# A change to a kernel

A Trainium2 kernel in raw Bass. Each change is traced through the code before it is run; then its result is given, and at the end why.

## The inputs

The reference program's inputs, by name, type and shape:

~~~text
x: float32 [3125, 128]
src: int32 [103125]
dst: int32 [103125]
edge_attr_64: float32 [103125, 64]
L0_gnn_W1: float32 [128, 128]
L0_gnn_b1: float32 [128]
L0_gnn_W2: float32 [128, 128]
L0_gnn_b2: float32 [128]
L1_gnn_W_in: float32 [128, 128]
L1_gnn_b_in: float32 [128]
L1_gnn_W_out: float32 [128, 128]
L1_gnn_b_out: float32 [128]
L1_gnn_w_ih: float32 [384, 256]
L1_gnn_w_hh: float32 [384, 128]
L1_gnn_b_ih: float32 [384]
L1_gnn_b_hh: float32 [384]
L2_gnn_u: float32 [64, 64]
L2_gnn_w1: float32 [256, 256]
L2_gnn_b1: float32 [256]
L2_gnn_w2: float32 [256, 256]
L2_gnn_b2: float32 [256]
L2_gnn_w3: float32 [256, 128]
L2_gnn_b3: float32 [128]
L3_gnn_Ws0: float32 [128, 256]
L3_gnn_Wn0: float32 [128, 256]
L3_gnn_b0: float32 [256]
L3_gnn_Ws1: float32 [256, 128]
L3_gnn_Wn1: float32 [256, 128]
L3_gnn_b1: float32 [128]
~~~

## The kernel

This version passes the check below. Parts that the changes do not touch are left out, as marked.

~~~python
from contextlib import ExitStack
import concourse.bass as bass
from concourse import mybir
F32 = mybir.dt.float32
F32R = mybir.dt.float32r
BF16 = mybir.dt.bfloat16
FP16 = mybir.dt.float16
U8 = mybir.dt.uint8
I32 = mybir.dt.int32
ALU = mybir.AluOpType
ACT = mybir.ActivationFunctionType
AX = mybir.AxisListType
N = 3125
E = 103125
D = 128
DE = 64
LO, HI = 125, 25
# ... lines 18 to 25 left out
QL = 126
NQ = 5
Q_AT = (0, QL, 2 * QL, 3 * QL, NBK + 1 - QL)
# ... lines 29 to 44 left out
NP = CH * NC
# ... lines 46 to 51 left out
INDEX_BANKS = ((0, QL), (QL, NS))
# ... lines 53 to 57 left out
FLAG_FROM = 13
# ... lines 59 to 62 left out
assert LO * HI == N and HI % 2 == 1 and PAIRED + LO == N and EPP * LO == E and GP * GE == EPP and NBK * BW == N and Q_AT[3] + QL >= Q_AT[4] and Q_AT[4] % 2 == 0 and QL % 2 == 0 and NE * EW == N and NGP * EB - 3 == NE
def gnn_program(nc, x, src, dst, edge_attr, p, out):
    with ExitStack() as ctx:
# ... lines 66 to 72 left out
        eaT = sb("eaT", [D, NP], F32)
        rowb = sb("rowb", [D, NP], F32)
        wa = sb("wa", [D, HI * D], F32)
        wb = sb("wb", [D, HI * D], F32)
# ... lines 77 to 87 left out
        mean_w = sb("mean_w", [D, 1], F32)
        cols = sb("cols", [D, 32], F32)
# ... lines 90 to 105 left out
        bank = [ctx.enter_context(nc.psum_tensor(f"bank{i}", [128, 512], F32)) for i in range(8)]
# ... lines 107 to 110 left out
        before = free[:, 0:GP * NS * 2].bitcast(BF16).rearrange("p (g b) -> p g b", g=GP)
# ... lines 112 to 118 left out
        picked = free_all[:QL, at_free + 20000:at_free + 20000 + NQ * QL * 4].bitcast(F32)
        first_edge = free_all[:QL, at_free + 23000:at_free + 23000 + NQ * 4].bitcast(F32)
        lists_i = wa[:QL, 0:NQ * 2 * SLOTS].bitcast(I32)
        list_at = 1800
        half_i = eaT[:QL, list_at - 2 * SLOTS:list_at - SLOTS].bitcast(I32)
        src_odd = eaT[:QL, list_at - SLOTS:list_at]
        hi_i = eaT[:QL, list_at:list_at + SLOTS].bitcast(I32)
        dst_25 = eaT[:QL, list_at + SLOTS:list_at + 2 * SLOTS]
        list_bf = eaT[:QL, list_at + 2 * SLOTS:list_at + 4 * SLOTS].bitcast(BF16).rearrange("p (q k s) -> p q k s", q=2, k=2)
        edge_at = list_at + 4 * SLOTS
        starts_f = eaT[0:1, edge_at:edge_at + NE + 1]
        ends_f = eaT[0:1, edge_at + 128:edge_at + 128 + NE + 1]
# ... lines 131 to 160 left out
        one_bf = wb[:, 6 * TE * DE:6 * TE * DE + 1].bitcast(BF16)[:, 0:1]
        upper = [a[:, :].bitcast(BF16).rearrange("p (w h) -> p w h", h=2) for a in oh_dst_row]
        ea_in = [a[:, r * TE * DE:(r + 1) * TE * DE].rearrange("p (j f) -> p j f", j=TE)
                 for a, n in ((wb, 6), (rowb[:, 2 * nd:], RE - 6)) for r in range(n)]
# ... lines 165 to 170 left out
        l2w1a = wl3[0:DE, 256:512]
        l2w1b = wl3[DE:2 * DE, 256 + D:512]
        l2w1u = wl3[0:DE, 512:768]
        l2w3 = wl3[:, 768:1024].rearrange("p (k n) -> p k n", k=2)
        l2w2 = wl1[:, 3 * D:7 * D].rearrange("p (k n) -> p k n", k=2)
        ws0, wn0 = wl3[:, 0:256], wl3[:, 256:512]
        ws1 = wl3[:, 512:768].rearrange("p (k n) -> p k n", k=2)
        wn1 = wl3[:, 768:1024].rearrange("p (k n) -> p k n", k=2)
        def late(h, a, n):
            return counts_all[:, h, RAW_AT + 4 * a:RAW_AT + 4 * (a + n)].bitcast(F32)
        bias_w = late(22, 0, 2 * D).rearrange("p (k n) -> p k n", k=2)
        BIAS_AT, PARTS = 96, 3
        bias_rows = slice(BIAS_AT, BIAS_AT + 2 * PARTS)
        bias_f = eaT[bias_rows, 0:3 * D]
        bias_part = wb[bias_rows, 14 * D:17 * D].bitcast(BF16)[:, 0:3 * D]
        bias_bf = wl1[bias_rows, 0:3 * D].bitcast(BF16)[:, 0:3 * D]
        has_edges = eaT[bias_rows, :].bitcast(BF16)[:, 0:NP]
        edge_rows = eaT[bias_rows, :].bitcast(BF16)[:, NP:2 * NP]
        raw_ih = counts_all[:, 19:22, RAW_AT:RAW_AT + 8 * D].bitcast(F32)
        raw_hh = counts_all[:, 19:22, RAW_AT + 8 * D:RAW_AT + 12 * D].bitcast(F32)
        raw = [late(18, 0, D), late(18, D, D)] + [late(19 + w // 2, w % 2 * D, D) for w in range(6)] + [late(19 + g, 2 * D, D) for g in range(3)]
        C_B1, C_B2, C_BIH, C_BHH, C_L2B1, C_L2B2, C_L2B3, C_L3B0, C_L3B1, C_U, C_L2BU = \
            0, 1, 2, 5, 8, 10, 12, 13, 15, 16, 17
        C_BR, C_BZ, C_EPS = 19, 20, 21
        C_BN, C_BF, FOLD_AT = 28, 29, 400
        C_BIN, C_BOUT, C_MIN, C_MOUT, C_MID, C_LOW = 22, 23, 24, 25, 26, 27
        one_hot = stage[:, 0:NP]
        node_no = stage[:, NP:2 * NP]
        g_rows = tmp[:LO, 0, 0:2 * D]
# ... lines 200 to 202 left out
        g_bad = small[:, 6:7]
# ... lines 204 to 206 left out
        g_flag_lists = small[0:1, 4:5].bitcast(I32)
        g_odd = small[:, 5:6]
        g_flag_odd = small[0:1, 7:8].bitcast(I32)
        s = {n: sem(n) for n in (
            "edges_in x_in w_in const_made starts_made idx_made pool_w dve_w "
            "slots_clean list_made list_t list_kept lo_hot key_hot dst_hot unit_made unit_kept ea_made ea_kept deg_in deg_out "
# ... lines 213 to 217 left out
            "flag_lists a_table_made a_key_made a_hot a_used a_kept out_again bias_split ea_twice fold_made fold_kept masks_made l2_b1 l2_b2 bu_made flag_part flag_made "
# ... lines 219 to 302 left out
        def z_group(i, k):
# ... lines 304 to 309 left out
            return wb[:LO, o:o + n * D].rearrange("p (h f) -> p h f", h=n)
# ... lines 311 to 342 left out
        def l2_hidden(st, c, m):
            return tmp[:, 2 * (c % 2) + m, :] if st else wb[:, chunk(2 * (c % 2) + m)]
# ... lines 345 to 358 left out
        def flag_of_lists(eng):
            eng.wait_ge(s["flag_lists"], 2)
            return eng.value_load(g_flag_lists, min_val=0, max_val=1)
# ... lines 362 to 396 left out
        def general_one_hots(dve, k, taken, keep, again=None):
            step = 16 if isinstance(GENERAL[k][0], str) else 32
            with dve.If(taken):
# ... lines 400 to 414 left out
                if again is not None:
                    again()
        def general_products(pe, k, taken, after, again=None):
# ... lines 418 to 431 left out
            with pe.If(taken) if taken is not None else ExitStack():
# ... lines 433 to 440 left out
                if again is not None:
# ... lines 442 to 446 left out
        def _(sp):
# ... lines 448 to 455 left out
            def destinations(e):
                if e == QL // BW + 1:
# ... lines 458 to 479 left out
            sp.wait_ge(s["ea_kept"], -(-sent // (EW * EB)))
            sp.dma_start(deg_row[:, 0:sent], eaT[DE:DE + 1, 0:sent]).then_inc(s["deg_out"], 16)
# ... lines 482 to 486 left out
            with sp.If(flag_of_lists(sp)):
                sp.wait_ge(s["a_kept"], 1)
                sp.dma_start(deg_d.rearrange("(a n) -> a n", a=1), eaT[DE:DE + 1, :]).then_inc(s["deg_again"], 16)
                sp.wait_ge(s["deg_again"], 16)
                degrees_to_tiles(s["deg_again"])
            sp.wait_ge(s["fold_kept"], 3)
            sp.wait_ge(s["bias_split"], 4)
            sp.dma_start(gate_w_d, gate_w).then_inc(s["ws_out"], 16)
            sp.dma_start(eaT[DE:2 * DE, :], eaT[0:DE, :]).then_inc(s["ea_twice"], 16)
# ... lines 496 to 503 left out
            with sp.If(flag_of_odd(sp)):
                sp.wait_ge(s["gates_done"], 4 * NC)
                sp.dma_start(eaT[DE:2 * DE, :], eaT[0:DE, :]).then_inc(s["ea_twice"], 16)
# ... lines 507 to 516 left out
            with sp.If(flag_of(sp)):
                sp.wait_ge(s["g_redo"], R_NODES + 8)
                for k, (g, n) in enumerate(GROUPS):
                    sp.dma_start(rows_of_out(k), wb[:LO, g * D:(g + n) * D]).then_inc(s["out_again"], 16)
                sp.wait_ge(s["out_again"], 16 * NGR)
        @block.gpsimd
        def _(pool):
# ... lines 524 to 532 left out
            nc.gpsimd.memset(mean_w[:, :], 1.0 / D).then_inc(s["const_made"], 1)
            nc.gpsimd.memset(cols[:, C_EPS:C_EPS + 1], EPS).then_inc(s["const_made"], 1)
            nc.gpsimd.memset(g_bad, 0.0)
            nc.gpsimd.memset(ones_bf, 1.0).then_inc(s["const_made"], 1)
            nc.gpsimd.memset(eaT[:, N:NP], 0.0).then_inc(s["pad_made"], 1)
# ... lines 538 to 541 left out
            for a, n in ((0, NQ - 1), (NQ - 1, 1)):
                nc.gpsimd.iota(key_base[:, a:a + n], pattern=[[-QL * BK, n]], base=-Q_AT[a] * BK, channel_multiplier=-BK,
                               allow_small_or_imprecise_dtypes=True)
                nc.gpsimd.iota(past_block[:, a:a + n], pattern=[[QL * BW, n]], base=Q_AT[a] * BW + BW, channel_multiplier=BW,
                               allow_small_or_imprecise_dtypes=True)
                nc.gpsimd.iota(past_two[:, a:a + n], pattern=[[QL * BW, n]], base=Q_AT[a] * BW + 2, channel_multiplier=BW,
# ... lines 548 to 551 left out
            nc.gpsimd.affine_select(out=past_two[:, NQ - 1:NQ], in_=past_two[:, NQ - 1:NQ], compare_op=ALU.is_gt, fill=-1.0, base=last_at - Q_AT[NQ - 1],
# ... lines 553 to 556 left out
            for q in range(NQ):
                pool.wait_ge(s["idx_made"], q + 1)
                for k, ids in enumerate((dst, src)):
                    nc.gpsimd.indirect_dma_start(lists_i[:, (2 * q + k) * SLOTS:(2 * q + k + 1) * SLOTS], None, ids.rearrange("(e a) -> e a", a=1),
                                                 bass.IndirectOffsetOnAxis(list_idx[:QL, q:q + 1], 0)).then_inc(list_in[q], 16)
# ... lines 562 to 564 left out
            for k, c in enumerate((C_BIN, C_BOUT)):
                a = BIAS_AT + PARTS * k
                last = nc.gpsimd.tensor_copy(bias_w[:, k, a:a + PARTS], cols[:, c:c + 1].to_broadcast([D, PARTS]))
# ... lines 568 to 581 left out
        def _(act):
            def col_load(c, ap, n):
                act.dma_start(cols[0:ap.shape[0] // n, c:c + n], ap.rearrange("(k p) -> p k", k=n)).then_inc(s["w_in"], 16)
# ... lines 585 to 597 left out
            act.dma_start(cols[0:DE, C_U:C_U + 1], p["L2_gnn_u"][0:1, :].rearrange("a f -> f a")).then_inc(s["w_in"], 16)
# ... lines 599 to 603 left out
            nc.scalar.activation(small[:, 10:11], mean_w[:, :], ACT.Copy)
            def keep_lists(q):
                a, b = Q_AT[q], Q_AT[q] + QL
                turned = [bank[7][:, :].bitcast(BF16)[:, k * 256:(k + 1) * 256].rearrange("p (j c) -> p j c", j=2) for k in range(2)]
                act.wait_ge(s["list_t"], 2 * q + 2)
                nc.scalar.activation(lo_list[:, a:b, :], turned[0].rearrange("p j c -> p c j")[:, 0:QL, :], ACT.Copy).then_inc(s["list_kept"], 1)
                for m, (j, w) in enumerate(PARTS_KEY):
                    last = nc.scalar.activation(key_list[:, a // 2:b // 2, m, :],
                                                turned[1][:, j, 0:QL].rearrange("p (b j) -> p b j", j=2), ACT.Copy, bias=-float(HI * w))
                if q == NQ - 1:
                    for m in range(2):
                        last = nc.scalar.activation(key_last[:, :, m, :], turned[1][:, 1, last_at - a:QL].rearrange("p (b j) -> p b j", j=2),
                                                    ACT.Copy, bias=-float(HI * m))
                last.then_inc(s["list_kept"], 1)
            def odd_list(e):
                if e == QL // BW + 1:
# ... lines 620 to 628 left out
            def keep_edges(g):
                ne = len(edge_blocks(g))
                act.wait_ge(s["apart_made"], g + 1)
                nc.scalar.activation(eaT[0:DE + 1, EB * g * EW:(EB * g + ne) * EW], bank[5 + g % 2][0:DE + 1, FOLDED_AT:FOLDED_AT + ne * EW], ACT.Copy).then_inc(s["ea_kept"], 1)
# ... lines 633 to 641 left out
            def keep_fold(i):
                if i < 3:
# ... lines 644 to 646 left out
                    if i == 2:
                        nc.scalar.activation(cols[:, C_BF:C_BF + 3], bank[7][:, FOLD_AT:FOLD_AT + 3], ACT.Copy).then_inc(s["fold_kept"], 1)
# ... lines 649 to 651 left out
                if i == 3:
                    nc.scalar.activation(bias_f, bank[7][bias_rows, 0:3 * D], ACT.Copy).then_inc(s["bias_kept"], 1)
                else:
                    g, n = ((0, 4), (4, 2))[i - 4]
                    nc.scalar.activation(wl1[:, (3 + g) * D:(3 + g + n) * D], bank[7][:, 0:n * D], ACT.Copy).then_inc(s["fold_kept"], 1)
# ... lines 657 to 682 left out
            nc.scalar.activation(small[:, 0:1], mean_w[:, :], ACT.Sqrt)
# ... lines 684 to 712 left out
            def deviations(i, part):
                n = n_place(i, part)
                act.wait_ge(s["norm_var"], parts_until(i, part))
                nc.scalar.activation(n["sd"], n["var"], ACT.Sqrt, bias=cols[:LO, C_EPS:C_EPS + 1], scale=1.0 / D).then_inc(s["norm_sd"], 1)
# ... lines 717 to 746 left out
            def hidden_state(c, done):
                nc.scalar.activation(wa[:, chunk(c)], wb[:, chunk(c)], ACT.Relu, bias=cols[:, C_B1:C_B1 + 1]).then_inc(s[done], 1)
# ... lines 749 to 778 left out
            with act.If(taken):
                act.wait_ge(s["g_redo"], R_TILES + 4)
                nc.scalar.activation(n_whole("sd")[:, 0:20], n_whole("var")[:, 0:20], ACT.Sqrt, bias=cols[:LO, C_EPS:C_EPS + 1], scale=1.0 / D).then_inc(s["g_redo"], 1)
# ... lines 782 to 801 left out
            nc.scalar.activation(small[:, 1:2], mean_w[:, :], ACT.Sigmoid)
            for c in range(NC):
# ... lines 804 to 806 left out
                nc.scalar.activation(gate_place(c, 0), bank[0][:, 0:CH], ACT.Sigmoid, bias=cols[:, C_BR:C_BR + 1]).then_inc(s["gate_r"], 1)
                act.wait_ge(s["gates_done"], 4 * c + 2)
                nc.scalar.activation(gate_place(c, 1), bank[1][:, 0:CH], ACT.Sigmoid, bias=cols[:, C_BZ:C_BZ + 1], scale=-1.0).then_inc(s["gate_z"], 1)
# ... lines 810 to 814 left out
                nc.scalar.activation(gate_place(c, 3), gate_place(c, 2), ACT.Tanh, bias=cols[:, C_BN:C_BN + 1]).then_inc(s["gate_n"], 1)
                if c == 5:
                    deviations(1, 0)
            def hidden(st, c):
# ... lines 819 to 822 left out
                for m in range(2):
                    last = nc.scalar.activation(l2_hidden(st, c, m), bank[2 * st + m][:, 0:CH], ACT.Identity, bias=cols[:, bcol + m:bcol + m + 1])
# ... lines 825 to 830 left out
            nc.scalar.activation(small[:, 0:1], mean_w[:, :], ACT.Sqrt)
# ... lines 832 to 860 left out
            for c in range(NC):
                act.wait_ge(s["l3_h"], c + 1)
                for m in range(2):
                    last = nc.scalar.activation((wb, eaT)[m][:, chunk(c)], bank[2 * (c % 2) + m][:, 0:CH], ACT.Relu,
                                                bias=cols[:, C_L3B0 + m:C_L3B0 + m + 1])
# ... lines 866 to 881 left out
            with act.If(taken):
                act.wait_ge(s["g_redo"], R_NODES + 4)
                nc.scalar.activation(n_whole("sd"), n_whole("var"), ACT.Sqrt, bias=cols[:LO, C_EPS:C_EPS + 1], scale=1.0 / D).then_inc(s["g_redo"], 1)
        @block.vector
        def _(dve):
# ... lines 887 to 890 left out
            nc.vector.tensor_scalar(last_dst, g_last, 0.5, 1.0 / BW, ALU.add, ALU.mult).then_inc(s["dve_w"], 1)
            dve.wait_ge(s["dve_w"], landed.next())
            def compare(q0, q1):
                for g in range(GP):
                    nc.vector.tensor_scalar(before[:, g, q0:q1], block_no[:, q0:q1], last_dst[:, g:g + 1], None, ALU.is_gt).then_inc(s["before_made"], 1)
            def list_starts(q):
                b, at_q = (0, 0) if q == 0 else (1, Q_AT[q] - QL)
                nc.vector.scalar_tensor_tensor(picked[:, q * QL:(q + 1) * QL], bank[b][:QL, at_q:at_q + QL], float(GE), ident[:QL, :QL],
                                               ALU.mult, ALU.mult, accum_out=first_edge[:, q:q + 1]).then_inc(s["dve_w"], 1)
                dve.wait_ge(s["dve_w"], landed.next())
                nc.vector.tensor_scalar(list_idx[:QL, q:q + 1], first_edge[:, q:q + 1], float(E - SLOTS), None, ALU.min).then_inc(s["idx_made"], 1)
            def edge_starts(b):
# ... lines 903 to 905 left out
                nc.vector.tensor_scalar(starts_f[:, e0:e1], bank[b][0:1, first:q1 - q0:BW], float(GE), float(E - ECAP), ALU.mult, ALU.min).then_inc(s["dve_w"], 1)
# ... lines 907 to 910 left out
            def make_lists(q):
# ... lines 912 to 914 left out
                nc.vector.tensor_scalar(half_i, l_src, -0.5, 0.5, ALU.add, ALU.mult).then_inc(s["dve_w"], 1)
                nc.vector.tensor_scalar(hi_i, l_src, 0.5 - LO, 0.5 / LO, ALU.add, ALU.mult).then_inc(s["dve_w"], 1)
                nc.vector.tensor_scalar(dst_25, l_dst, float(HI), key_base[:QL, q:q + 1], ALU.mult, ALU.add).then_inc(s["dve_w"], 1)
# ... lines 918 to 921 left out
                nc.vector.scalar_tensor_tensor(dst_25, hi_i, 2.0, dst_25, ALU.mult, ALU.add).then_inc(s["dve_w"], 1)
# ... lines 923 to 927 left out
                nc.vector.scalar_tensor_tensor(src_odd, half_i, -2.0, l_src, ALU.mult, ALU.add).then_inc(s["dve_w"], 1)
                nc.vector.scalar_tensor_tensor(list_bf[:, q % 2, 0, :], hi_i, -float(LO), half_i, ALU.mult, ALU.add).then_inc(s["list_made"], 1)
# ... lines 930 to 938 left out
            nc.vector.tensor_tensor(unsorted, dst_i, dst_next, ALU.is_gt).then_inc(s["dve_w"], 1)
            dve.wait_ge(s["dve_w"], landed.n + 1)
            nc.vector.tensor_reduce(g_bad[:LO, :], unsorted, AX.X, ALU.max).then_inc(s["dve_w"], 1)
# ... lines 942 to 951 left out
            nc.vector.scalar_tensor_tensor(spans[:, 1:NE + 1], ends_f[:, 1:NE + 1], float(GE), starts_f[:, 0:NE], ALU.mult, ALU.subtract).then_inc(s["dve_w"], 1)
# ... lines 953 to 958 left out
            nc.vector.scalar_tensor_tensor(g_bad[0:1, :], g_most[0:1, :], float(ECAP), g_bad[0:1, :], ALU.is_gt, ALU.max).then_inc(s["dve_w"], 1)
            landed.next()
            for g in range(NGP):
                r, n = g % 2, blocks_of(g)
                b0 = g * GB
                dve.wait_ge(s["list_kept"], 2 * min((b0 + n - 1) // QL, NQ - 1) + 2)
# ... lines 965 to 983 left out
                if g == NQ:
                    nc.vector.tensor_tensor(crowded[:QL, :], lists_i.rearrange("p (q s) -> p q s", q=NQ)[:, :, SLOTS - 1], past_block[:QL, :],
                                            ALU.is_lt).then_inc(s["dve_w"], 1)
                    dve.wait_ge(s["dve_w"], landed.next())
                    nc.vector.scalar_tensor_tensor(crowded[:QL, :], list_idx[:QL, :], float(E - SLOTS), crowded[:QL, :], ALU.is_ge, ALU.is_lt).then_inc(s["dve_w"], 1)
                    dve.wait_ge(s["dve_w"], landed.next())
                    nc.vector.tensor_tensor(past_two[:QL, :], lists_i.rearrange("p (q s) -> p q s", q=NQ)[:, :, D], past_two[:QL, :],
                                            ALU.is_lt).then_inc(s["dve_w"], 1)
                    dve.wait_ge(s["dve_w"], landed.next())
                    nc.vector.tensor_tensor(crowded[:QL, :], crowded[:QL, :], past_two[:QL, :], ALU.max).then_inc(s["dve_w"], 1)
                    dve.wait_ge(s["dve_w"], landed.next())
# ... lines 995 to 1003 stand in the diff
                if g >= 2:
                    dve.wait_ge(s["ea_made"], EB * (g - 1))
                r0 = es[0] % RD
                nc.vector.scalar_tensor_tensor(oh_dst[r][:, 0:ne * TE, :],
                                               dst_e[:, r0:r0 + ne, :].rearrange("p e (j a) -> p (e j) a", a=1).to_broadcast([128, ne * TE, EW]), -float(EB * g * EW),
                                               iota_w[:, 0:ne * TE, :],
                                               ALU.add, ALU.is_equal).then_inc(s["dst_hot"], 1)
            bad_lists = flag_of_lists(dve)
            dve.wait_ge(s["ea_made"], NE)
            dve.wait_ge(s["unit_made"], NU)
# ... lines 1014 to 1019 left out
            general_one_hots(dve, 0, bad_lists, lambda c: nc.vector.tensor_copy(eaT[0:DE + 1, chunk(c)], bank[c][0:DE + 1, 0:CH]))
# ... lines 1021 to 1028 left out
            nc.vector.tensor_scalar(g_most[:LO, :], g_most[:LO, :], 120.0, None, ALU.is_gt).then_inc(s["dve_w"], 1)
            landed.next()
            dve.wait_ge(s["dve_w"], landed.next())
            nc.vector.tensor_tensor(g_any[:QL, :], g_most[:QL, :], g_bad[:QL, :], ALU.max).then_inc(s["flag_part"], 1)
            dve.wait_ge(s["sqrt_made"], 1)
            nc.vector.tensor_tensor(dis_col[:, :], dis_col[:, :], dis_tmp[:, :], ALU.mult).then_inc(s["dve_w"], 1)
# ... lines 1035 to 1037 left out
            def scaled_nodes(*groups):
                for g, n in [GROUPS[k] for k in groups]:
                    nc.vector.tensor_tensor(xn[:, g:g + n, :], xn[:, g:g + n, :],
                                            dis_col[:, g:g + n].rearrange("p (h a) -> p h a", a=1).to_broadcast([LO, n, D]),
                                            ALU.mult).then_inc(s["nodes_made"], 1)
            def low_nodes(*groups):
                for i in groups:
                    g, n = GROUPS[i]
                    dve.wait_ge(s["f_hi_made"], i + 1)
                    nc.vector.tensor_tensor(f_lo[:, g:g + n, :], xn[:, g:g + n, :], f_hi[:, g:g + n, :].bitcast(F32),
                                            ALU.subtract).then_inc(s["f_lo_made"], 1)
            scaled_nodes(0)
            dve.wait_ge(s["flag_made"], 1)
            nc.vector.tensor_scalar(g_flag, bank[3][0:1, 0:1], 0.0, None, ALU.is_gt).then_inc(s["flag_made"], 1)
# ... lines 1052 to 1061 left out
            nc.vector.tensor_tensor(dis_rest, dis_col[:, :], dis_part[:, 0, :], ALU.subtract).then_inc(s["dis_split"], 1)
            dve.wait_ge(s["dis_split"], 2)
            nc.vector.tensor_copy(dis_part[:, 1, :], dis_rest).then_inc(s["dis_split"], 1)
            dve.wait_ge(s["dis_split"], 3)
            nc.vector.tensor_tensor(dis_part[:, 2, :], dis_rest, dis_part[:, 1, :], ALU.subtract).then_inc(s["dis_split"], 1)
            dve.wait_ge(s["unit_kept"], NU)
            dve.wait_ge(s["pad_made"], 2)
            conv(0, 0, 0, 0)
            low_nodes(0, 1)
            scaled_nodes(2, 3)
            low_nodes(2)
            conv(0, 0, 0, 2)
            low_nodes(3)
            scaled_nodes(4)
# ... lines 1076 to 1082 stand in the diff
                nc.vector.tensor_reduce(cols[:, C_MID:C_MID + 1], ident[:, BIAS_AT:BIAS_AT + 2 * PARTS].rearrange("p (k n) -> p k n", k=2)[:, :, 1:3], AX.XY, ALU.add)
# ... lines 1084 to 1095 stand in the diff
                    if squared:
                        nc.vector.tensor_tensor(rowb[:, chunk(c)], rowb[:, chunk(c)], rowb[:, chunk(c)], ALU.mult).then_inc(s["rowb_sq"], 1)
                        dve.wait_ge(s["rowb_sq"], c + 1)
                    dve.wait_ge(s["set_d_used"], pair * 6 + (24 * q + 3 * off + 3 + 2))
                    kept = dest(c) if callable(dest) else dest[:, chunk(c)]
                    nc.vector.tensor_tensor(kept, bank[off][:, 0:CH], rowb[:, chunk(c)], ALU.mult).then_inc(s["sum_kept"], 1)
                def body(pair, last):
                    for h in range(2):
                        if first_last or h or not isinstance(pair, int) or pair:
                            conv(q, pair, h, 4)
                        ahead = not (last and h == 1)
                        if ahead:
                            conv(q, pair, h + 1, 0)
                        elif then is not None:
                            conv(then, 0, 0, 0)
                        if early is not None:
# ... lines 1112 to 1115 left out
                        if more is not None:
# ... lines 1117 to 1125 left out
            def lower_halves(i, groups=range(NGR)):
                for k in groups:
                    g, n = GROUPS[k]
                    dve.wait_ge(s["f_hi_made"], i * NGR + k + 1)
                    nc.vector.tensor_tensor(f_lo[:, g:g + n, :], bank[4 + k % 4][:LO, 0:n * D].rearrange("p (h f) -> p h f", h=n),
                                            f_hi[:, g:g + n, :].bitcast(F32), ALU.subtract).then_inc(s["f_lo_made"], 1)
# ... lines 1132 to 1140 left out
            def variances(i, part):
# ... lines 1142 to 1144 left out
                nc.vector.tensor_tensor(n["gap"], even, odd, ALU.subtract)
# ... lines 1146 to 1148 left out
                nc.vector.tensor_tensor(n["gap"], n["gap"], n["gap"], ALU.mult).then_inc(s["dve_w"], 1)
                dve.wait_ge(s["dve_w"], landed.next())
                nc.vector.scalar_tensor_tensor(n["var"], n["gap"], D / 4.0, n["var"], ALU.mult, ALU.add).then_inc(s["norm_var"], 1)
            def scales(i, part):
# ... lines 1153 to 1156 left out
                nc.vector.scalar_tensor_tensor(n["shift"], n["sum"], -0.5, n["scale"], ALU.mult, ALU.mult).then_inc(s["norm_scale"], 1)
            def scaled(i, k):
# ... lines 1159 to 1164 left out
                for h in range(n):
                    last = nc.vector.tensor_scalar(z_group(i, k)[:, h, :], bank[NORM_BANK[i][k]][:LO, h * D:(h + 1) * D],
                                                   p["scale"][:, o + h:o + h + 1], p["shift"][:, o + h:o + h + 1], ALU.mult, ALU.add)
# ... lines 1168 to 1172 left out
            def low_part(i, q, k):
                g, n = GROUPS[k]
                dve.wait_ge(s["f_hi_made"], q * NGR + k + 1)
                nc.vector.tensor_tensor(f_lo[:, g:g + n, :], z_group(i, k), f_hi[:, g:g + n, :].bitcast(F32), ALU.subtract).then_inc(s["f_lo_made"], 1)
            def sum_times_factor(k, dest, again=None):
                general_one_hots(dve, k, taken,
                                 lambda c: nc.vector.tensor_tensor(dest[:, chunk(c)], bank[c][:, 0:CH], rowb[:, chunk(c)], ALU.mult), again)
            def compared(j):
# ... lines 1181 to 1186 left out
                if g is not None:
# ... lines 1188 to 1203 left out
            def all_looked():
# ... lines 1205 to 1213 left out
                nc.vector.tensor_scalar(g_flag_odd, bank[2][0:1, 0:1], 0.0, None, ALU.is_gt).then_inc(s["flag_odd"], 1)
            nc.vector.memset(unlike, 0.0).then_inc(s["dve_w"], 1)
            landed.next()
            nc.vector.tensor_copy(corner, counts[:, HI - 1, PAIRED:N]).then_inc(s["corner_made"], 1)
            dve.wait_ge(s["dve_w"], landed.n)
            def state_times_factor(c, kept, done):
                dve.wait_ge(s[kept], c + 1)
                nc.vector.tensor_tensor(wa[:, chunk(c)], wa[:, chunk(c)], rowb[:, chunk(c)], ALU.mult).then_inc(s[done], 1)
            def states_again():
                nc.vector.tensor_copy(set_buffer(0, 0), counts[:, SETS[0][0]:sum(SETS[0]), chunk(0)])
                for c in range(NC - 1):
                    state_times_factor(c, "fm_again", "fm_again_f")
            def early_states(c):
                look(0, c)
# ... lines 1228 to 1235 stand in the diff
                    state_times_factor(c - 1, "fm_kept", "fm_more")
            flags = []
            neighbour_sum(0, wb, then=1, unrolled=True, early=early_states)
            taken = flags[0]
            dve.wait_ge(s["sum_kept"], NC)
            sum_times_factor(1, wb, states_again)
            lower_halves(1, (0, 1))
            state_times_factor(NC - 1, "fm_kept", "fm_more")
            lower_halves(1, (2, 3))
            conv(1, 0, 0, 2)
            lower_halves(1, (4, 5, 6))
            def with_input(c):
                return nc.vector.scalar_tensor_tensor(wa[:, chunk(c)], wb[:, chunk(c)], cols[:, C_B2:C_B2 + 1], xT[:, chunk(c)], ALU.add, ALU.add)
            def general_with_input(c):
                nc.vector.tensor_tensor(wb[:, chunk(c)], bank[c][:, 0:CH], rowb[:, chunk(c)], ALU.mult).then_inc(s["g_redo"], 1)
# ... lines 1251 to 1267 left out
            def input_added(c):
                nc.vector.scalar_tensor_tensor(wa[:, chunk(c)], tmp[:, 2, :], cols[:, C_B2:C_B2 + 1], xT[:, chunk(c)], ALU.add, ALU.add).then_inc(s["y_made"], 1)
            neighbour_sum(1, lambda c: tmp[:, 2, :], input_added, 2, unrolled=True, early=first_norm)
            general_one_hots(dve, 2, taken, general_with_input)
            with dve.If(taken):
# ... lines 1273 to 1283 left out
                nc.vector.tensor_tensor(gap, even, odd, ALU.subtract)
# ... lines 1285 to 1287 left out
                nc.vector.tensor_tensor(gap, gap, gap, ALU.mult).then_inc(s["g_redo"], 1)
                dve.wait_ge(s["g_redo"], R_TILES + 3)
                nc.vector.scalar_tensor_tensor(var, gap, D / 4.0, var, ALU.mult, ALU.add).then_inc(s["g_redo"], 1)
# ... lines 1291 to 1293 left out
                nc.vector.scalar_tensor_tensor(shift, total, -0.5, scale, ALU.mult, ALU.mult).then_inc(s["g_redo"], 1)
                dve.wait_ge(s["g_redo"], R_TILES + 7)
                for k, (g, n) in enumerate(GROUPS[0:4]):
                    for h in range(n):
                        last = nc.vector.tensor_scalar(z_group(0, k)[:, h, :], bank[NORM_BANK[0][k]][:LO, h * D:(h + 1) * D],
                                                       scale[:, g + h:g + h + 1], shift[:, g + h:g + h + 1], ALU.mult, ALU.add)
# ... lines 1300 to 1321 left out
            dve.wait_ge(s["fold_kept"], 3)
            nc.vector.tensor_tensor(cols[:, C_BR:C_BZ + 1], cols[:, C_BIH:C_BIH + 2], cols[:, C_BHH:C_BHH + 2], ALU.add).then_inc(s["dve_w"], 1)
            nc.vector.tensor_tensor(cols[:, C_BN:C_BN + 1], cols[:, C_BIH + 2:C_BIH + 3], cols[:, C_BF + 2:C_BF + 3], ALU.add)
            dve.wait_ge(s["dve_w"], landed.next())
            nc.vector.tensor_tensor(cols[:, C_BR:C_BZ + 1], cols[:, C_BR:C_BZ + 1], cols[:, C_BF:C_BF + 2], ALU.add).then_inc(s["dve_w"], 1)
            dve.wait_ge(s["dve_w"], landed.next())
            nc.vector.tensor_scalar(cols[:, C_BZ:C_BZ + 1], cols[:, C_BZ:C_BZ + 1], -1.0, None, ALU.mult).then_inc(s["dve_w"], 1)
# ... lines 1329 to 1332 left out
            general_one_hots(dve, 4, odd_kind, lambda c: nc.vector.tensor_copy(wb[:, chunk(c)], bank[c][:, 0:CH]))
            with dve.If(odd_kind):
                dve.wait_ge(s["ea_twice"], 16)
                nc.vector.tensor_scalar(edge_rows, rowb[bias_rows, :], cols[bias_rows, C_MIN:C_MIN + 1], None, ALU.mult).then_inc(s["odd_w"], 1)
                dve.wait_ge(s["odd_w"], 1)
                nc.vector.scalar_tensor_tensor(edge_rows, wb[bias_rows, 0:NP], cols[bias_rows, C_MOUT:C_MOUT + 1], edge_rows, ALU.mult, ALU.add).then_inc(s["odd_w"], 1)
                dve.wait_ge(s["odd_w"], 2)
                nc.vector.tensor_scalar(wb[:, 0:NP], wb[:, 0:NP], 1.0, None, ALU.max).then_inc(s["odd_w"], 1)
                dve.wait_ge(s["odd_w"], 3)
                nc.vector.reciprocal(wb[:, 0:NP], wb[:, 0:NP]).then_inc(s["odd_w"], 1)
                dve.wait_ge(s["odd_w"], 4)
                nc.vector.tensor_scalar(has_edges, edge_rows, 0.0, None, ALU.is_gt)
                nc.vector.tensor_copy(cols[:, C_BN:C_BN + 1], cols[:, C_BIH + 2:C_BIH + 3])
                nc.vector.tensor_tensor(cols[:, C_BR:C_BZ + 1], cols[:, C_BIH:C_BIH + 2], cols[:, C_BHH:C_BHH + 2], ALU.add).then_inc(s["odd_w"], 1)
                dve.wait_ge(s["odd_w"], 5)
                nc.vector.tensor_scalar(cols[:, C_BZ:C_BZ + 1], cols[:, C_BZ:C_BZ + 1], -1.0, None, ALU.mult).then_inc(s["odd_w"], 1)
                dve.wait_ge(s["odd_w"], 6)
            general_one_hots(dve, 5, odd_kind,
                             lambda c: nc.vector.tensor_tensor(wb[:, chunk(c)], bank[c][:, 0:CH], wb[:, chunk(c)], ALU.mult))
            for c in range(NC):
                dve.wait_ge(s["gates_done"], 4 * c + 3)
                dve.wait_ge(s["gate_r"], c + 1)
                nc.vector.scalar_tensor_tensor(gate_place(c, 2), bank[3][:, 0:CH], cols[:, C_BHH + 2:C_BHH + 3], gate_place(c, 0), ALU.add, ALU.mult).then_inc(s["gate_h"], 1)
# ... lines 1356 to 1362 left out
                if c == 5:
                    variances(1, 0)
                    dve.wait_ge(s["l2_bias"], 1)
                    nc.vector.tensor_tensor(cols[:, C_L2BU:C_L2BU + 2], cols[:, C_L2B1:C_L2B1 + 2], bank[7][:, 0:2], ALU.add).then_inc(s["bu_made"], 1)
# ... lines 1367 to 1372 left out
                nc.vector.tensor_tensor(gate_place(c, 0), gate_place(c, 3), xT[:, chunk(c)], ALU.subtract).then_inc(s["dve_w"], 1)
                dve.wait_ge(s["dve_w"], landed.next())
                nc.vector.tensor_tensor(gate_place(c, 0), gate_place(c, 0), gate_place(c, 1), ALU.mult).then_inc(s["dve_w"], 1)
                dve.wait_ge(s["dve_w"], landed.next())
                nc.vector.scalar_tensor_tensor(wa[:, chunk(c)], xT[:, chunk(c)], 2.0, gate_place(c, 0), ALU.mult, ALU.add).then_inc(s["gate_y"], 1)
            def leaky(st, c):
                dve.wait_ge(s[f"l2_b{st + 1}"], c + 1)
                for m in range(2):
                    h = l2_hidden(st, c, m)
                    last = nc.vector.scalar_tensor_tensor(h, h, 0.01, h, ALU.mult, ALU.max)
# ... lines 1383 to 1391 left out
            for c in range(NC):
# ... lines 1393 to 1419 left out
                nc.vector.scalar_tensor_tensor(wa[:, chunk(c)], bank[4][:, 0:CH], cols[:, C_L2B3:C_L2B3 + 1], xT[:, chunk(c)],
# ... lines 1421 to 1441 left out
            def general_with_state(c):
                nc.vector.tensor_tensor(wa[:, chunk(c)], bank[c][:, 0:CH], rowb[:, chunk(c)], ALU.mult).then_inc(s["g_redo"], 1)
                dve.wait_ge(s["g_redo"], R_TILES + 9 + c)
                return nc.vector.tensor_tensor(wa[:, chunk(c)], wa[:, chunk(c)], xT[:, chunk(c)], ALU.add)
            def own_part(c):
                dve.wait_ge(s["l3_y"], c + 1)
                nc.vector.scalar_tensor_tensor(wa[:, chunk(c)], bank[2 + c % 2][:, 0:CH], cols[:, C_L3B1:C_L3B1 + 1], xT[:, chunk(c)],
# ... lines 1449 to 1469 left out
            with dve.If(taken):
                for c in range(NC):
                    dve.wait_ge(s["g_redo"], R_SUMS + NC)
                    nc.vector.scalar_tensor_tensor(wa[:, chunk(c)], bank[c][:, 0:CH], cols[:, C_L3B1:C_L3B1 + 1], wa[:, chunk(c)], ALU.add, ALU.add).then_inc(s["g_redo"], 1)
# ... lines 1474 to 1481 left out
                nc.vector.tensor_tensor(n_whole("gap"), even, odd, ALU.subtract)
# ... lines 1483 to 1485 left out
                nc.vector.tensor_tensor(n_whole("gap"), n_whole("gap"), n_whole("gap"), ALU.mult).then_inc(s["g_redo"], 1)
                dve.wait_ge(s["g_redo"], R_NODES + 3)
                nc.vector.scalar_tensor_tensor(n_whole("var"), n_whole("gap"), D / 4.0, n_whole("var"), ALU.mult, ALU.add).then_inc(s["g_redo"], 1)
# ... lines 1489 to 1491 left out
                nc.vector.scalar_tensor_tensor(n_whole("shift"), n_whole("sum"), -0.5, n_whole("scale"), ALU.mult, ALU.mult).then_inc(s["g_redo"], 1)
                dve.wait_ge(s["g_redo"], R_NODES + 7)
                for k, (g, n) in enumerate(GROUPS):
                    for h in range(n):
                        last = nc.vector.tensor_scalar(wb[:LO, (g + h) * D:(g + h + 1) * D], bank[k][:LO, h * D:(h + 1) * D],
                                                       n_whole("scale")[:, g + h:g + h + 1], n_whole("shift")[:, g + h:g + h + 1], ALU.mult, ALU.add)
                last.then_inc(s["g_redo"], 1)
        @block.tensor
        def _(pe):
            mm = nc.tensor.matmul
# ... lines 1502 to 1504 left out
            for b, (q0, q1) in enumerate(INDEX_BANKS):
                for g in range(GP):
                    pe.wait_ge(s["before_made"], GP * b + g + 1)
                    last = mm(bank[b][:, 0:q1 - q0], ones_bf[:LO, :].to_broadcast([LO, D]), before[:, g, q0:q1], start=g == 0, stop=g == GP - 1)
                last.then_inc(s["before_summed"], 1)
            def transpose_lists(q):
# ... lines 1511 to 1513 left out
                for k in range(2):
                    pe.wait_ge(s["list_made"], 2 * q + k + 1)
                    for j in range(2):
                        last = nc.tensor.transpose(flat[:, (2 * k + j) * 128:(2 * k + j) * 128 + QL], list_bf[:, q % 2, k, j * 128:(j + 1) * 128],
                                                   ident_bf[:QL, :QL])
                    last.then_inc(s["list_t"], 1)
            def fold_quads(g):
                pe.wait_ge(s["apart_kept"], g + 1)
                for k in range(len(edge_blocks(g))):
                    last = mm(bank[5 + g % 2][0:DE + 1, FOLDED_AT + k * EW:FOLDED_AT + (k + 1) * EW], apart[:, g % 2, k, :], fold[:, 0:EW], start=True, stop=True)
                last.then_inc(s["apart_made"], 1)
            xn = wa[:LO, :].rearrange("p (h f) -> p h f", h=HI)
            def x_turned(i):
# ... lines 1527 to 1533 stand in the diff
                    last = nc.tensor.transpose(bank[7][:, h * LO:(h + 1) * LO], xn[:, g + h, :], ident[:LO, :LO])
                last.then_inc(s["xt_made"], 1)
            def x_times_w(i):
                g, n = GROUPS[i]
                if i == 0:
                    pe.wait_ge(s["w_in"], 14 * 16)
                pe.wait_ge(s["xt_kept"], i + 1)
                for h in range(n):
                    last = mm(bank[7][:LO, h * D:(h + 1) * D], xT[:, tile_nodes(g + h)], wt["L0_gnn_W1"], start=True, stop=True)
                last.then_inc(s["xw_made"], 1)
            def fold_step(i):
# ... lines 1545 to 1547 left out
                elif i < 4:
                    pe.wait_ge(s["raw_kept"], i)
                    if i == 3:
                        pe.wait_ge(s["fold_kept"], 1)
                        pe.wait_ge(s["bias_w_made"], 1)
                else:
                    pe.wait_ge(s["bias_kept"], 1)
                    pe.wait_ge(s["fold_kept"], i - 3)
                if i < 3:
                    for k in range(4 if i < 2 else 1):
                        last = nc.tensor.transpose(bank[7][:, k * D:(k + 1) * D], raw[2 + 4 * i + k], ident[:, :])
                    if i == 2:
                        for g in range(3):
                            for k in range(2):
                                last = mm(bank[7][:, FOLD_AT + g:FOLD_AT + g + 1], wt[f"wih{2 * g + k}"], cols[:, C_BIN + k:C_BIN + k + 1], start=(k == 0), stop=(k == 1))
                    last.then_inc(s["raw_t"], 1)
                    return
                if i == 3:
                    for g in range(3):
                        for k in range(2):
                            last = mm(bank[7][:, g * D:(g + 1) * D], bias_w[:, k, :], wt[f"wih{2 * g + k}"], start=(k == 0), stop=(k == 1))
                else:
                    for k in range(4 if i == 4 else 2):
                        w = 4 * (i - 4) + k
                        last = mm(bank[7][:, k * D:(k + 1) * D], raw[w % 2], wt[f"wih{w}"], start=True, stop=True)
                last.then_inc(s["fold_made"], 1)
            transpose_lists(0)
            for g in range(NGP):
# ... lines 1576 to 1578 left out
                for u, (ug, i, n) in enumerate(UNITS):
# ... lines 1580 to 1583 left out
                    for b in range(n):
                        keys = oh_key[r][:, (i + b) // 2, :, :, (i + b) % 2].rearrange("p m k -> p (m k)")
                        mm(bank[u % UB][:, b * BK:(b + 1) * BK], oh_lo[r][:, i + b, :, 0], keys[:, 0:BK], start=True, stop=False)
                        if g == NGP - 1:
                            mm(bank[u % UB][:, b * BK:b * BK + 2 * HI], oh_lo[r][:, i + b, :, 1],
                               oh_last[:, (i + b) // 2, :, :, (i + b) % 2].rearrange("p m k -> p (m k)"), start=False, stop=False)
                        last = mm(bank[u % UB][:, b * BK + 2 * HI:(b + 1) * BK], oh_lo[r][:, i + b, :, 1], keys[:, BK:NK * HI], start=False, stop=True)
# ... lines 1591 to 1594 left out
                if g >= 2:
                    pe.wait_ge(s["ea_kept"], g - 1)
                pe.wait_ge(ea_ready[r], 16 * edges_of_side(g))
                for k, e in enumerate(edge_blocks(g)):
                    for j in range(TE):
                        quad = 32 * (j % 4)
                        at = (k * TE + j) * EW
                        mm(bank[5 + r][quad:quad + 32, k * (DE + 1):k * (DE + 1) + DE], oh_dst_row[r][:, at:at + 32], ea_in[e % RE][:, j, :], start=(j < 4), stop=(j >= 4))
                    for j in range(TE):
                        quad = 32 * (j % 4)
                        at = (k * TE + j) * EW
                        last = mm(bank[5 + r][quad:quad + 32, k * (DE + 1) + DE:(k + 1) * (DE + 1)], upper[r][:, at:at + 32, 1], one_bf, start=(j < 4), stop=(j >= 4))
                    last.then_inc(s["ea_made"], 1)
                if g:
                    fold_quads(g - 1)
                if 0 <= g - FOLD_FROM < FOLD_STEPS:
# ... lines 1611 to 1619 stand in the diff
            fold_quads(NGP - 1)
            pe.wait_ge(s["ea_kept"], NGP)
            for h in range(2 * SENT, HI):
                last = mm(bank[7][:LO, h:h + 1], eaT[DE:DE + 1, tile_nodes(h)], ident[DE:DE + 1, DE:DE + 1], start=True, stop=True)
            last.then_inc(s["deg_turned"], 1)
            pe.wait_ge(s["unit_kept"], NU)
            pe.nop().then_inc(s["g_used"], 1)
            pe.nop().then_inc(s["o_used"], 1)
            pe.nop().then_inc(s["a_used"], 1)
            general_products(pe, 0, bad_lists, [("xt_kept", NGR)])
            pe.wait_ge(s["flag_part"], 2)
            mm(bank[3][0:1, 0:1], g_any[:QL, :], mean_w[:QL, 0:1], start=True, stop=True).then_inc(s["flag_made"], 1)
            taken = flag_of(pe)
            def sum_chunk(q, t, h, between=None, looking=False, middle=None):
                for u, (first, n) in enumerate(SETS):
# ... lines 1635 to 1650 left out
                    if u == 2 and middle is not None:
                        middle(t * 2 + h)
                    if u == 3 and between is not None:
                        between(t * 2 + h)
                    rhs = set_buffer(u, m)
                    for k in range(n):
                        mm(bank[h][:, 0:CH], f_hi[:, first + k, :], rhs[:, k, :], start=(first + k == 0), stop=False)
                        last = mm(bank[h][:, 0:CH], f_lo[:, first + k, :], rhs[:, k, :], start=False, stop=(first + k == HI - 1))
                    last.then_inc(s["set_a_used"] if u % 2 else s["set_d_used"], 1)
            def turned(j):
# ... lines 1661 to 1663 left out
                if look_bank(j) is bank[7] and look_bank(j - 1) is bank[7]:
                    pe.wait_ge(s["unlike_made"], j)
                for i in range(n):
                    of = words[:, HI - 1, (h + i) * LO:(h + i + 1) * LO] if g is None else words[:, 2 * (g + i) + r, h * LO:(h + 1) * LO]
# ... lines 1668 to 1687 left out
            def spread(bnk, parts, n):
                for h in range(n):
                    for k in range(3):
                        last = mm(bnk[:, h * LO:(h + 1) * LO], parts[:, k, h:h + 1].to_broadcast([LO, D]), ident_bf[:LO, :LO], start=(k == 0), stop=(k == 2))
# ... lines 1692 to 1722 left out
            def state_tiles(k):
                g, n = GROUPS[k]
                for h in range(n):
                    last = mm(bank[4 + k % 4][:LO, h * D:(h + 1) * D], wa[:, tile_nodes(g + h)], wt["L0_gnn_W2"], start=True, stop=True)
# ... lines 1727 to 1747 left out
            general_products(pe, 1, taken, [("sum_kept", NC), ("fm_more", NC - 1)], tiles_again)
# ... lines 1749 to 1774 left out
            for c in range(NC):
                if c == NC - 1:
                    pe.wait_ge(s["odd_made"], 1)
                    mm(bank[2][0:1, 0:1], g_odd[:LO, :], mean_w[:LO, 0:1], start=True, stop=True).then_inc(s["flag_odd"], 1)
# ... lines 1779 to 1781 left out
            def input_gates(c, g, two_sums):
                last = mm(bank[g][:, 0:CH], wt[f"wih{2 * g}"], wa[:, chunk(c)], start=True, stop=not two_sums and g == 2)
                if two_sums:
                    mm(bank[g][:, 0:CH], wt[f"wih{2 * g + 1}"], wb[:, chunk(c)], start=False, stop=False)
                if g < 2:
                    last = mm(bank[g][:, 0:CH], wt[f"whh{g}"], xT[:, chunk(c)], start=False, stop=not two_sums)
                if two_sums:
                    last = mm(bank[g][:, 0:CH], bias_bf[:, g * D:(g + 1) * D], has_edges[:, chunk(c)], start=False, stop=True)
                last.then_inc(s["gates_done"], 1)
            def gates(two_sums):
                for c in range(NC):
# ... lines 1793 to 1802 left out
                    mm(bank[3][:, 0:CH], wt["whh2"], xT[:, chunk(c)], start=True, stop=True).then_inc(s["gates_done"], 1)
# ... lines 1804 to 1808 left out
                    if c == 4:
                        pe.wait_ge(s["l2w_in"], 80)
                        for m in range(2):
                            last = mm(bank[7][:, m:m + 1], l2w1u[:, m * D:(m + 1) * D], cols[0:DE, C_U:C_U + 1], start=True, stop=True)
# ... lines 1813 to 1832 left out
            def hidden1(c):
# ... lines 1834 to 1836 left out
                for m in range(2):
                    mm(bank[m][:, 0:CH], l2w1x[:, m * D:(m + 1) * D], xT[:, chunk(c)], start=True, stop=False)
                if c == 0:
                    pe.wait_ge(s["ea_twice"], 16)
                mm(bank[0][:, 0:CH], l2w1a[:, 0:D], eaT[0:DE, chunk(c)], start=False, stop=True)
                mm(bank[1][:, 0:CH], l2w1b, eaT[DE:2 * DE, chunk(c)], start=False, stop=True).then_inc(s["l2_h1"], 1)
            def hidden2(c):
# ... lines 1844 to 1848 left out
                for m in range(2):
                    for k in range(2):
                        last = mm(bank[2 + m][:, 0:CH], l2w2[:, k, m * D:(m + 1) * D], l2_hidden(0, c, k), start=(k == 0), stop=(k == 1))
                last.then_inc(s["l2_h2"], 1)
            def result(c):
# ... lines 1854 to 1856 left out
                for k in range(2):
                    last = mm(bank[4][:, 0:CH], l2w3[:, k, :], l2_hidden(1, c, k), start=(k == 0), stop=(k == 1))
# ... lines 1859 to 1896 left out
            for c in range(NC):
# ... lines 1898 to 1901 left out
                for m in range(2):
                    mm(bank[2 * (c % 2) + m][:, 0:CH], ws0[:, m * D:(m + 1) * D], xT[:, chunk(c)], start=True, stop=False)
                    last = mm(bank[2 * (c % 2) + m][:, 0:CH], wn0[:, m * D:(m + 1) * D], wa[:, chunk(c)], start=False, stop=True)
                last.then_inc(s["l3_h"], 1)
            def hidden_tile(o, n):
                mm(o, wb[:, n], wn1[:, 0, :], start=True, stop=False)
                return mm(o, eaT[:, n], wn1[:, 1, :], start=False, stop=True)
            node_tiles(4, hidden_tile, "l3_hk")
            def own_state(b, c):
                mm(bank[b][:, 0:CH], ws1[:, 0, :], wb[:, chunk(c)], start=True, stop=False)
                return mm(bank[b][:, 0:CH], ws1[:, 1, :], eaT[:, chunk(c)], start=False, stop=True)
# ... lines 1913 to 1954 left out
~~~

## The check

Each version is built for the chip and then run in the instruction-level simulator with its race detector on. The run must end, and the outputs must be finite and agree with the reference within bounds. A version can fail by a data race, a semaphore race, a deadlock, NaN or inf, wrong values, a read of memory that it has not written, or a refusal by the build. The simulator fills memory that was never written with NaN and refuses most reads of bytes that still belong to an earlier tile.

## Change 1, to the kernel above

~~~diff
--- before.py
+++ after.py
@@ -995,9 +995,9 @@
                     nc.vector.tensor_reduce(g_most[:QL, :], crowded[:QL, :], AX.X, ALU.max).then_inc(s["dve_w"], 1)
                     dve.wait_ge(s["dve_w"], landed.next())
                     nc.vector.tensor_tensor(g_bad[:QL, :], g_bad[:QL, :], g_most[:QL, :], ALU.max).then_inc(s["flag_part"], 1)
-                if g == FLAG_FROM + 1:
+                if g == FLAG_FROM + 3:
                     dve.wait_ge(s["flag_lists"], 1)
-                    nc.vector.tensor_scalar(g_flag_lists, bank[5][0:1, 400:401], 0.0, None, ALU.is_gt).then_inc(s["flag_lists"], 1)
+                    nc.vector.tensor_scalar(g_flag_lists, bank[7][0:1, 0:1], 0.0, None, ALU.is_gt).then_inc(s["flag_lists"], 1)
                 es = edge_blocks(g)
                 ne = len(es)
                 dve.wait_ge(dst_ready[g % 3], 16 * sum(len(edge_blocks(i)) for i in range(g % 3, g + 1, 3)))
@@ -1076,7 +1076,7 @@
             low_nodes(4)
             scaled_nodes(5, 6)
             low_nodes(5, 6)
-            def bias_parts():
+            def bias_masks():
                 dve.wait_ge(s["const_made"], 7)
                 for m, a in ((C_MIN, BIAS_AT), (C_MOUT, BIAS_AT + PARTS)):
                     nc.vector.tensor_reduce(cols[:, m:m + 1], ident[:, a:a + PARTS], AX.X, ALU.add)
@@ -1084,12 +1084,13 @@
                 nc.vector.tensor_reduce(cols[:, C_LOW:C_LOW + 1], ident[:, BIAS_AT + 2:BIAS_AT + 2 * PARTS:PARTS], AX.X, ALU.add).then_inc(s["masks_made"], 1)
                 dve.wait_ge(s["bias_kept"], 1)
                 dve.wait_ge(s["masks_made"], 1)
-                mid, low = cols[bias_rows, C_MID:C_MID + 1], cols[bias_rows, C_LOW:C_LOW + 1]
-                for m in (mid, low):
-                    nc.vector.tensor_copy(bias_part, bias_f).then_inc(s["bias_split"], 1)
-                    dve.wait_ge(s["bias_split"], 1 if m is mid else 3)
-                    nc.vector.scalar_tensor_tensor(bias_f if m is mid else bias_bf, bias_part, m, bias_f, ALU.mult, ALU.subtract).then_inc(s["bias_split"], 1)
-                    dve.wait_ge(s["bias_split"], 2 if m is mid else 4)
+            def bias_part_taken(k):
+                m = cols[bias_rows, (C_MID, C_LOW)[k]:(C_MID, C_LOW)[k] + 1]
+                dve.wait_ge(s["bias_split"], 2 * k)
+                nc.vector.tensor_copy(bias_part, bias_f).then_inc(s["bias_split"], 1)
+                dve.wait_ge(s["bias_split"], 2 * k + 1)
+                nc.vector.scalar_tensor_tensor((bias_f, bias_bf)[k], bias_part, m, bias_f, ALU.mult, ALU.subtract).then_inc(s["bias_split"], 1)
+                dve.wait_ge(s["bias_split"], 2 * k + 2)
             def neighbour_sum(q, dest, more=None, then=None, unrolled=False, first_last=True, squared=False, early=None):
                 def keep(pair, off):
                     c = pair * 2 + off
@@ -1228,8 +1229,10 @@
                 if c == 0:
                     dve.wait_ge(s["row_kept"], NGR)
                     dve.wait_ge(s["pads_made"], 2)
-                if c == 1:
-                    bias_parts()
+                if c == 4:
+                    bias_masks()
+                if c in (5, 6):
+                    bias_part_taken(c - 5)
                 if c == 3:
                     flags.append(flag_of(dve))
                 if c:
@@ -1527,7 +1530,7 @@
                 g, n = GROUPS[i]
                 if i == 0:
                     pe.wait_ge(s["x_in"], 16 * (PAIRS + 1))
-                    pe.wait_ge(s["fold_kept"], 3)
+                    pe.wait_ge(s["flag_lists"], 2)
                 else:
                     pe.wait_ge(s["xw_kept"], i)
                 for h in range(n):
@@ -1611,9 +1614,9 @@
                     fold_step(g - FOLD_FROM)
                 if g == FLAG_FROM:
                     pe.wait_ge(s["flag_part"], 1)
-                    pe.wait_ge(s["ea_kept"], g)
-                    mm(bank[5][0:1, 400:401], g_bad[:QL, :], mean_w[:QL, 0:1], start=True, stop=True).then_inc(s["flag_lists"], 1)
-                if g == FLAG_FROM + 2:
+                    pe.wait_ge(s["fold_kept"], 3)
+                    mm(bank[7][0:1, 0:1], g_bad[:QL, :], mean_w[:QL, 0:1], start=True, stop=True).then_inc(s["flag_lists"], 1)
+                if g == FLAG_FROM + 5:
                     bad_lists = flag_of_lists(pe)
                 if 0 <= g - X_STEPS < 2 * NGR:
                     (x_turned, x_times_w)[(g - X_STEPS) % 2]((g - X_STEPS) // 2)
~~~

### Trace

1. The diff, in order.
- DVE flag read: moves from g == FLAG_FROM + 1 (14) to FLAG_FROM + 3 (16), and from `bank[5][0:1, 400:401]` to `bank[7][0:1, 0:1]`; semaphore `flag_lists`.
- `bias_parts` is split into `bias_masks` and `bias_part_taken(k)`; it touches `cols`, `bias_f` (eaT), `bias_part` (wb), `bias_bf` (wl1), `bias_split` and `masks_made`.
- `early_states`: masks move from c == 1 to c == 4, and the two parts go to c == 5 and c == 6.
- `x_turned(0)`: waits for `flag_lists` 2 in place of `fold_kept` 3.
- PE: the flag product goes to bank 7 after `fold_kept` 3, and `bad_lists` is loaded at g == 18, not 15.

2. Sizes. N = 3125 with `Q_AT[4]` = NBK + 1 - 126 even and at most 504 gives NBK = 625, BW = 5. NE fits in the 128-column gap of `starts_f`, so NE = 125 and EW = 25. NGP * EB = 128, and with a step at g = 18 NGP is 32 and EB 4. NC is at least 7, because a chunk must fit 512 fp32 and 3125 > 6 * 512, and at most 8, because `bank[c]` is indexed by it.

3. Flag product at PE g = 13. Can `fold_kept` reach 3? Its increments are keep_fold(2), (4) and (5), three in all. keep_fold(5) needs fold_step(5), issued at g = FOLD_FROM + 5. FOLD_FROM is left out, as is the ACT position of `keep_fold`. If the last fold step is at g = 12, the wait resembles the one fold_step(5) makes on keep_fold(4) an iteration earlier. A FOLD_FROM above 8 would deadlock, but nothing printed shows that.

4. Contents of bank 7 around the flag. Fold step 5 writes it, ACT reads it and adds the third `fold_kept`; only then does PE write [0:1, 0:1] with start and stop. DVE waits for `flag_lists` 1, reads, and adds 1. `x_turned(0)` waits for 2 before writing bank 7. `transpose_lists` also uses bank 7 but for lists q < 5, and fold steps follow it. The Trainium skill's PSUM page makes any two engines on one bank and quadrant a collision, so order per bank is what matters; the two `flag_lists` waits give it on the printed lines. The removed `fold_kept` wait is covered by the one at g = 13 on the same queue, provided X_STEPS is not below 13.

5. Cycle between PE and DVE? DVE reaches the flag at g = 16 after building one-hots into buffers with r = g % 2, which need PE's products of g = 14. DVE g = 15 also waits for `ea_made` 4 * 14 = 56, that is PE g = 13. PE waits for `flag_lists` 2 at X_STEPS, after the products of that g, and 2 * NGR = 14 steps inside 32 iterations give X_STEPS at most 18. With 18 this closes: PE has finished g = 18. The load of `bad_lists` at g = 18 closes likewise. The ACT place of its own flag load is left out.

6. Operands of the product: `g_bad[:QL, :]` and `mean_w[:QL, 0:1]`, unchanged. `flag_part` 1 follows the last write of `g_bad`. The meaning of `flag_lists` stays 1 from PE, 2 from DVE, so no wait has two possible sources.

7. Bias semaphores. k = 0 waits for 0, copies (1), waits for 1, subtracts (2), waits for 2. k = 1 waits for 2, copies (3), waits for 3, subtracts (4), waits for 4. The same sequence as before. `mid` and `low` come from C_MID and C_LOW; C_MID is written before C_LOW on the same queue, and `masks_made` is awaited. Are c = 5 and 6 reached? `general_products(pe, 1, ...)` needs `fm_more` NC - 1, from c = 1 to NC - 1, and NC is at least 7, so c = 6 exists.

8. SP's `bias_split` 4 now arrives later; it protects `bias_f` from the DMA into eaT rows 64 to 127. The copy follows all four increments, so that order holds. `bias_bf` is written before PE's odd-path use. Closed.

9. The scratch place. `bias_part = wb[bias_rows, 14 * D:17 * D].bitcast(BF16)[:, 0:3 * D]`: rows 96 to 101, 384 bf16 values, hence fp32 columns 1792 to 1983 of wb. Who else owns these columns during the first sum? `neighbour_sum(0, wb, ...)` stores its result through `kept = dest[:, chunk(c)]`, all 128 rows of wb. With NC = 7, CH is at least 447; at CH = 448 chunk 4 is columns 1792 to 2239 and holds the scratch completely. Other sizes put it in chunk 3 or 4, or at NC = 8 mostly in chunk 4.

10. Formerly, at c == 1, chunk 4 of wb had not been summed, so scratch use was harmless. At c = 5, has chunk 4 been stored? The same call to `early_states(5)` ends with `state_times_factor(4, "fm_kept", "fm_more")`, which waits for `fm_kept` 5. That needs ACT's `hidden_state(4)`, `activation(wa[:, chunk(c)], wb[:, chunk(c)], ACT.Relu, ...)`, which needs the sum in wb chunk 4. DVE itself writes that sum, and a wait on it would never end if the write came later in its own queue. So keep of chunk 4 is issued before `bias_part_taken(0)`.

11. Is ACT's read of wb chunk 4 finished before the scratch write? `bias_part_taken(0)` waits only for `bias_split` 0, already true. The `fm_kept` 5 wait comes after it, in the `if c:` branch. The previous call waited for `fm_kept` 4, which covers chunk 3 only. So DVE's `tensor_copy(bias_part, bias_f)` writes wb rows 96 to 101 of chunk 4 while ACT's Relu may still be reading, or not yet have begun. The overview page of the Trainium skill says engines run independently and only semaphores order them. Could `look(0, 5)` contain such a wait? Its body is left out; it deals with comparisons of counts, and nothing printed ties it to `fm_kept`.

12. The DVE store of chunk 4 and the following copy into the same bytes have no visible wait between them either. If ACT read late, six features of hidden state for up to 192 nodes would hold bf16 bias pairs, giving wrong values also. At c = 6 the write of `bias_part` comes after `fm_kept` 5, so ACT's read is over there; only c = 5 is exposed.

13. Weighing. The flag hunks close as far as the printed lines go, with unseen constants. The bias hunk moves a scratch write from before chunk 4 exists to after it is stored, with ACT's read unordered. The race detector should report this ahead of any value comparison. Forecast: a data race on wb between ACT's Relu of chunk 4 and DVE's copy into `bias_part`.

Verdict before the run: it fails with a data race (chance of passing: 12 in 100).

### Result

The version failed with a data race.

~~~text
RaceCondition: Single-core race (core 0)
WRITE(wb) without proper synchronization with prior op READ(wb) which is Activation instruction #402, but this WRITE is only synchronized with Activation instructions through #401.
Prior Instruction I-2858 : ACT Activation wait:S[sum_kept]>=5 out=[dt.float32@wa_set+1568:[[3200, 128], [1, 392]]] in=[dt.float32@wb_set+1568:[[3200, 128], [1, 392]], dt.float32@cols_set:[[32, 128], [1, 1]], 1, 0] func=ActivationFunctionType.Relu  update:S[fm_kept]++1
Current Instruction I-3975 : DVE TensorCopy wait:S[bias_split]>=0 out=[dt.bfloat16@wb_set+617984:[[6400, 6], [1, 384]]] in=[dt.float32@eaT_set+301056:[[3136, 6], [1, 384]]]  update:S[bias_split]++1
~~~

## Trying a fix

Step 11 found it: instruction I-3975 is the copy at c == 5, I-2858 the chunk 4 Relu. Step 12 misses one thing: `wb_set+1568` and 392 columns end chunk 4 at 1960, so scratch 1792 to 1983 enters chunk 5, exposing c == 6 too.

~~~diff
--- before.py
+++ after.py
@@ -1232,10 +1232,10 @@
                 if c == 4:
                     bias_masks()
-                if c in (5, 6):
-                    bias_part_taken(c - 5)
                 if c == 3:
                     flags.append(flag_of(dve))
                 if c:
                     state_times_factor(c - 1, "fm_kept", "fm_more")
+                if c in (6, 7):
+                    bias_part_taken(c - 6)
             flags = []
             neighbour_sum(0, wb, then=1, unrolled=True, early=early_states)
~~~

At c == 6 the scratch write now follows the wait for `fm_kept` 6, so the Relus of chunks 4 and 5 have read it. Since `fm_more` NC - 1 must be reached, c == 7 exists and `bias_split` still ends at 4. The risk is a left-out wait for `bias_split` before c == 7, or a flag fault in the bank 7 lines that this race hid. Passing is likelier. Chance of passing: 82 in 100.

The patched version passed the check.

The run confirms that waiting for `fm_kept` 6 and 7 before the two scratch writes cures the race; the patched version was not run on a chip. That c == 6 was exposed as well is likely from the columns and the printed waits, but the body of `look` is left out and no run showed it alone. Each bias part comes one chunk later than the change set it, so `bias_split` 4 does too. The flag hunks passed only together with the rest.

## Why change 1 failed

While a buffer holds stored data, scratch borrowed from it may be written only where every other engine's read of that data in those bytes is ordered before the write. The overview page of the Trainium skill gives the ground: engines run in parallel and only semaphores order them. Before the change, `bias_parts()` ran whole at c == 1, before the sums of chunks 4 and 5 were stored in `wb`. A chip could be harmed, if the Relu is late (not run).

The trace in hindsight. The forecast was right, and steps 10 and 11 decided it. Step 12 is false in "only c = 5 is exposed": the scratch reaches 24 columns into chunk 5, and at c = 6 the wait for `fm_kept` 6 likewise follows the write, so that exposure is likely there too (not run alone). Step 9 left the size open; the message settles CH = 392, so NC = 8. Step 11's doubt about the left-out body of `look` is settled for c = 5: no wait there covered the Relu. Steps 3 to 5 rested on left-out constants; the patched version keeps those flag hunks and passes.

To carry over. When a block using borrowed scratch moves in a loop, compute which chunks its bytes overlap and check, for each scratch write, that every other engine's read of what those bytes already hold is ordered before it. A wait that follows the write in the same iteration does not order it.
